# A change to a kernel

A Trainium2 kernel in Tile. Each change is traced through the code before it is run; then its result is given, and at the end why.

## The kernel

This version passes the check below. Parts that the changes do not touch are left out, as marked.

~~~python
from contextlib import ExitStack
import concourse.bass as bass
import concourse.tile as tile
from concourse import mybir
from concourse.masks import make_identity
from concourse._compat import with_exitstack
F32 = mybir.dt.float32
I32 = mybir.dt.int32
AF = mybir.ActivationFunctionType
ALU = mybir.AluOpType
AX = mybir.AxisListType
PSUM = bass.MemoryType.PSUM
DRAM = bass.MemoryType.DRAM
P = 128
NB = 4
NC = 4
NS = 16
# ... lines 18 to 24 stand in the diff
S_CW, S_CB, S_BDT, S_D, S_NW, S_AL, S_RS = 0, 16, 20, 24, 28, 30, 94
S_ALL = 95
@with_exitstack
def mamba_then_moe(ctx, tc, x, w_in, w_dt, w_bc, w_out, small, w_r, w1, b1, w2, b2, out, capacity=CAPACITY):
    nc = tc.nc
    B, L, DM = x.shape
    KM = DM // P
# ... lines 32 to 38 stand in the diff
    dram = ctx.enter_context(tc.tile_pool(name="dram", bufs=1, space=DRAM))
    x1_d = dram.tile([NTOK, DM], F32, tag="x1_d", name="x1_d")
    lg_d = dram.tile([NTOK, NE], F32, tag="lg_d", name="lg_d")
    ein_d = dram.tile([NSLOT, DM], F32, tag="ein_d", name="ein_d")
    eo_d = dram.tile([NSLOT, DM], F32, tag="eo_d", name="eo_d")
    const = ctx.enter_context(tc.tile_pool(name="const", bufs=1))
    ident = const.tile([P, P], F32, tag="ident", name="ident")
    make_identity(nc, ident)
    ones = const.tile([P, P], F32, tag="ones", name="ones")
    nc.gpsimd.memset(ones, 1.0)
    tri = const.tile([P, P], F32, tag="tri", name="tri")
    nc.gpsimd.memset(tri, 1.0)
    nc.gpsimd.affine_select(
        out=tri, in_=tri, compare_op=ALU.is_gt, fill=0.0, base=0,
        pattern=[[1, P]], channel_multiplier=-1,
    )
    desc = const.tile([P, NE], F32, tag="desc", name="desc")
    for e in range(NE):
        nc.gpsimd.memset(desc[:, e : e + 1], float(NE - e))
    eps_ln = const.tile([P, 1], F32, tag="eps_ln", name="eps_ln")
    nc.gpsimd.memset(eps_ln, 1e-5)
    gates = const.tile([P, 2, NT], F32, tag="gates", name="gates")
# ... lines 61 to 70 stand in the diff
        zr //= 2
    for i in range(NSLOT // (P * zr)):
        nc.sync.dma_start(
# ... lines 74 to 82 stand in the diff
        )
        def wide(v):
            return v.unsqueeze(2).to_broadcast([P, N, NE])
        descb = desc.unsqueeze(1).to_broadcast([P, N, NE])
        def small_tile(tag):
            return route.tile([P, N], F32, tag=tag, name=f"{tag}_{g}")
        def big_tile(tag):
            return route.tile([P, N, NE], F32, tag=tag, name=f"{tag}_{g}")
        red = small_tile("red")
        nc.vector.tensor_reduce(red, lg, AX.X, ALU.max)
        nc.vector.tensor_tensor(lg, lg, wide(red), ALU.subtract)
        nc.scalar.activation(lg, lg, AF.Exp)
        nc.vector.tensor_reduce(red, lg, AX.X, ALU.add)
        nc.vector.reciprocal(red, red)
        nc.vector.tensor_tensor(lg, lg, wide(red), ALU.mult)
        oh, top, e_of = [], [], []
        for k in range(2):
            pk = small_tile(f"pk{k}")
            nc.vector.tensor_reduce(pk, lg, AX.X, ALU.max)
            ok = big_tile(f"oh{k}")
            nc.vector.tensor_tensor(ok, lg, wide(pk), ALU.is_equal)
            nc.vector.tensor_tensor(ok, ok, descb, ALU.mult)
            mk = small_tile(f"mk{k}")
            nc.vector.tensor_reduce(mk, ok, AX.X, ALU.max)
            nc.vector.tensor_tensor(ok, ok, wide(mk), ALU.is_equal)
            if k == 0:
                nc.vector.scalar_tensor_tensor(lg, ok, -2.0, lg, ALU.mult, ALU.add)
            nc.vector.tensor_scalar(mk, mk, -1.0, float(NE), ALU.mult, ALU.add)
            oh.append(ok)
            top.append(pk)
            e_of.append(mk)
        nc.vector.tensor_tensor(red, top[0], top[1], ALU.add)
        nc.vector.reciprocal(red, red)
        both = big_tile("both")
        nc.vector.tensor_tensor(both, oh[0], oh[1], ALU.add)
        flat = both.rearrange("p i e -> p (i e)")
        within = ps_mm.tile([P, 512], F32, tag="mm", name=f"within_{g}")
        total = ps_mm.tile([P, 512], F32, tag="mm", name=f"total_{g}")
        nc.tensor.matmul(within[:, : N * NE], tri, flat, start=True, stop=True)
        nc.tensor.matmul(total[:, : N * NE], ones, flat, start=True, stop=True)
        tot = route.tile([P, NE, N], F32, tag="tot", name=f"tot_{g}")
        nc.vector.tensor_copy(
            tot.rearrange("p e i -> p i e"),
            total[:, : N * NE].rearrange("p (i e) -> p i e", e=NE),
        )
        keep_on = route.tile([P, NE, N], F32, tag="keep_on", name=f"keep_on_{g}")
        nc.vector.memset(keep_on, 1.0)
        nc.vector.memset(keep_on[:, :, 0:1], 0.0)
        incl = route.tile([P, NE, N], F32, tag="incl", name=f"incl_{g}")
        nc.vector.tensor_tensor_scan(
            incl.rearrange("p e i -> p (e i)"),
            keep_on.rearrange("p e i -> p (e i)"),
            tot.rearrange("p e i -> p (e i)"),
            0.0, ALU.mult, ALU.add,
        )
        nc.vector.tensor_tensor(tot, incl, tot, ALU.subtract)
        nc.vector.tensor_tensor(
            tot, tot, carry.unsqueeze(2).to_broadcast([P, NE, N]), ALU.add
        )
        nc.vector.tensor_tensor(carry, carry, incl[:, :, N - 1], ALU.add)
        pos = lg
        nc.vector.tensor_tensor(
            pos,
            within[:, : N * NE].rearrange("p (i e) -> p i e", e=NE),
            tot.rearrange("p e i -> p i e"),
            ALU.add,
        )
        slot_s = route.tile([P, 2, N], I32, tag="slot_s", name=f"slot_s_{g}")
        for k in range(2):
            nc.vector.tensor_tensor(oh[k], oh[k], pos, ALU.mult)
            pk = small_tile("place")
            nc.vector.tensor_reduce(pk, oh[k], AX.X, ALU.add)
            keep = small_tile("keep")
            nc.vector.tensor_scalar(keep, pk, float(capacity), None, ALU.is_lt)
            gk = small_tile("gk")
            nc.vector.tensor_tensor(gk, top[k], red, ALU.mult)
            nc.vector.tensor_tensor(gates[:, k, t0 : t0 + N], gk, keep, ALU.mult)
            nc.vector.tensor_tensor(pk, pk, keep, ALU.mult)
            nc.vector.scalar_tensor_tensor(
                pk, e_of[k], float(capacity), pk, ALU.mult, ALU.add
            )
            nc.vector.tensor_copy(slot_g[:, k, t0 : t0 + N], pk)
            nc.vector.tensor_scalar(
                keep, keep, -2.0 * NSLOT, 2.0 * NSLOT, ALU.mult, ALU.add
            )
            nc.vector.tensor_tensor(pk, pk, keep, ALU.add)
            nc.vector.tensor_copy(slot_s[:, k, :], pk)
        for i in range(N):
            row = rows.tile([P, DM], F32, tag="row", name=f"row_{g}_{i}")
            nc.sync.dma_start(out=row, in_=x1_d[(t0 + i) * P : (t0 + i + 1) * P, :])
            for k in range(2):
                nc.gpsimd.indirect_dma_start(
                    out=ein_d[:, :],
                    out_offset=bass.IndirectOffsetOnAxis(ap=slot_s[:, k, i : i + 1], axis=0),
                    in_=row,
                    in_offset=None,
                    bounds_check=NSLOT - 1,
                    oob_is_err=False,
                )
    with ExitStack() as mctx:
# ... lines 183 to 193 stand in the diff
        nc.sync.dma_start(out=w_in_sb, in_=w_in.rearrange("(k p) o -> p k o", p=P))
        w_dt_sb = wpool.tile([P, NC, NC * P], F32, tag="w_dt", name="w_dt_sb")
        nc.sync.dma_start(out=w_dt_sb, in_=w_dt.rearrange("(k p) o -> p k o", p=P))
        w_bc_sb = wpool.tile([P, NC, 48], F32, tag="w_bc", name="w_bc_sb")
        nc.sync.dma_start(out=w_bc_sb, in_=w_bc.rearrange("(k p) o -> p k o", p=P))
        w_out_sb = wpool.tile([P, NC, DM], F32, tag="w_out", name="w_out_sb")
# ... lines 200 to 205 stand in the diff
            return t
        r_dt = (0.1 - 0.001) / 2.0
        c_dt = (0.1 + 0.001) / 2.0
        k_dt = 0.5 / (r_dt + 1e-8)
        b_tanh = column(-c_dt * k_dt, "b_tanh")
# ... lines 211 to 283 stand in the diff
                for i in range(2):
                    o = 2 * half + i
                    for k in range(KM):
                        nc.tensor.matmul(
                            pp[:, i * S : (i + 1) * S],
                            w_in_sb[:, k, o * P : (o + 1) * P],
                            xnT[:, k * S : (k + 1) * S],
                            start=(k == 0), stop=(k == KM - 1),
# ... lines 292 to 299 stand in the diff
                    cut = sg[:, at : at + 2 * S]
                    nc.scalar.activation(cut, pp[:, : 2 * S], AF.Tanh, scale=0.5)
# ... lines 302 to 309 stand in the diff
                    c = 2 * half + i
                    for k in range(KCONV):
# ... lines 312 to 376 stand in the diff
                    c = 2 * half + i
                    for k in range(NC):
                        nc.tensor.matmul(
# ... lines 380 to 516 stand in the diff
                )
                pt = ps_mm.tile([P, 512], F32, tag="mm", name=f"pt_{nm}_{tt}")
                for k in range(KM):
# ... lines 520 to 526 stand in the diff
                    nc.tensor.matmul(
                        pl[:R, :NE], vT[:, k * R : (k + 1) * R], w_r_sb[:, k, :],
                        start=(k == 0), stop=(k == KM - 1),
# ... lines 530 to 570 stand in the diff
        wp = ectx.enter_context(tc.tile_pool(name="ew", bufs=2))
        hp = ectx.enter_context(tc.tile_pool(name="eh", bufs=2))
        ps_e = ectx.enter_context(tc.tile_pool(name="ps_e", bufs=4, space=PSUM))
        b1s = hp.tile([P, NE * NH], F32, tag="b1s", name="b1s", bufs=1)
        nc.sync.dma_start(out=b1s, in_=b1)
        for e in range(NE):
            w1s = wp.tile([P, KM, HF], F32, tag="w1s", name=f"w1s_{e}")
            nc.sync.dma_start(out=w1s, in_=w1[e].rearrange("(k p) h -> p k h", p=P))
            w2s = wp.tile([P, NH, DM], F32, tag="w2s", name=f"w2s_{e}")
            nc.scalar.dma_start(out=w2s, in_=w2[e].rearrange("(k p) o -> p k o", p=P))
            b2s = wp.tile([P, DM], F32, tag="b2s", name=f"b2s_{e}")
            nc.sync.dma_start(out=b2s, in_=b2[e].partition_broadcast(P))
            for t in range(capacity // blk):
                nm = f"{e}_{t}"
                at = e * capacity + t * blk
                xe = hp.tile([P, NSB, DM], F32, tag="xe", name=f"xe_{nm}", bufs=3)
                nc.sync.dma_start(
                    out=xe, in_=ein_d[at : at + blk, :].rearrange("(s p) d -> p s d", p=P)
                )
                xeT = hp.tile([P, KM, blk], F32, tag="xeT", name=f"xeT_{nm}")
                for k in range(KM):
                    pt = ps_mm.tile([P, 512], F32, tag="mm", name=f"ept_{nm}_{k}")
                    for s in range(NSB):
                        nc.tensor.transpose(
                            pt[:, s * P : (s + 1) * P], xe[:, s, k * P : (k + 1) * P], ident
                        )
                    nc.vector.tensor_copy(xeT[:, k, :], pt[:, :blk])
                hT = hp.tile([P, NH, blk], F32, tag="hT", name=f"hT_{nm}")
                for c in range(NH):
                    ph = ps_e.tile([P, 512], F32, tag="ph", name=f"ph_{nm}_{c}")
                    for k in range(KM):
                        nc.tensor.matmul(
                            ph[:, :blk], w1s[:, k, c * P : (c + 1) * P], xeT[:, k, :],
                            start=(k == 0), stop=(k == KM - 1),
                        )
                    bias = b1s[:, e * NH + c : e * NH + c + 1]
                    if c % 2:
                        nc.vector.tensor_scalar(hT[:, c, :], ph[:, :blk], bias, 0.0, ALU.add, ALU.max)
                    else:
                        nc.scalar.activation(hT[:, c, :], ph[:, :blk], AF.Relu, bias=bias)
                oe = hp.tile([P, NSB, DM], F32, tag="oe", name=f"oe_{nm}")
                for s in range(NSB):
                    po = ps_mm.tile([P, 512], F32, tag="mm", name=f"epo_{nm}_{s}")
                    for c in range(NH):
                        nc.tensor.matmul(
                            po[:, :DM], hT[:, c, s * P : (s + 1) * P], w2s[:, c, :],
                            start=(c == 0), stop=(c == NH - 1),
                        )
                    nc.vector.tensor_tensor(oe[:, s, :], po[:, :DM], b2s, ALU.add)
                nc.scalar.dma_start(
                    out=eo_d[at : at + blk, :].rearrange("(s p) d -> p s d", p=P), in_=oe
                )
    with tc.tile_pool(name="comb", bufs=4) as cp:
        for i in range(NT):
            row = cp.tile([P, DM], F32, tag="row1", name=f"row1_{i}")
            nc.sync.dma_start(out=row, in_=x1_d[i * P : (i + 1) * P, :])
            for k in range(2):
                got = cp.tile([P, DM], F32, tag=f"got{k}", name=f"got{k}_{i}")
                nc.gpsimd.indirect_dma_start(
# ... lines 630 to 636 left out
                nc.vector.scalar_tensor_tensor(
                    row, got, gates[:, k, i : i + 1], row, ALU.mult, ALU.add
                )
            st = cp.tile([P, 6], F32, tag="st2", name=f"st2_{i}")
            nc.vector.bn_stats(st, row)
            mv = cp.tile([P, 2], F32, tag="mv2", name=f"mv2_{i}")
            nc.vector.bn_aggr(mv, st)
            rs = cp.tile([P, 1], F32, tag="rs2", name=f"rs2_{i}")
            nc.scalar.activation(rs, mv[:, 1:2], AF.Sqrt, bias=eps_ln)
            nc.vector.reciprocal(rs, rs)
            nc.vector.tensor_scalar(row, row, mv[:, 0:1], rs, ALU.subtract, ALU.mult)
            nc.sync.dma_start(out=out[i * P : (i + 1) * P, :], in_=row)
def laid_out(i):
# ... lines 650 to 655 left out
    w_bc[:, :16] = w_b.T
    w_bc[:, 32:] = w_c.T
    rs = np.broadcast_to(np.asarray(i["L0_attn_residual_scale"]).reshape(1, 1), (P, 1))
    small = np.concatenate(
        [
# ... lines 661 to 666 left out
            rs,
# ... lines 668 to 671 left out
    return {
        "x": np.asarray(i["L0_attn_x"]),
        "w_in": np.asarray(i["L0_attn_W_in"]).T,
        "w_dt": np.asarray(i["L0_attn_W_dt"]).T,
        "w_bc": w_bc,
        "w_out": np.asarray(i["L0_attn_W_out"]).T,
        "small": small,
        "w_r": np.asarray(i["L0_ffn_w_router"]),
        "w1": np.asarray(i["L0_ffn_w1"]),
        "b1": b1.reshape(-1, P).T,
# ... lines 682 to 684 left out
def build(arrays, capacity=CAPACITY):
# ... lines 686 to 691 left out
    B, L, DM = arrays["x"].shape
    out = nc.dram_tensor("out_y", (B * L, DM), F32, kind="ExternalOutput").ap()
# ... lines 694 to 703 left out
~~~

## The check

Each version is built for the chip and then run in the instruction-level simulator with its race detector on. The run must end, and the outputs must be finite and agree with the reference within bounds. A version can fail by a data race, a semaphore race, a deadlock, NaN or inf, wrong values, a read of memory that it has not written, or a refusal by the build. The simulator fills memory that was never written with NaN and refuses most reads of bytes that still belong to an earlier tile. Tile gives a tile its slot at its first write; tiles of one tag take their slots in the order in which the code first writes them, while other ready work may be reordered; a deadlock over slots is found when the kernel is built.

## Change 1, to the kernel above

~~~diff
--- before.py
+++ after.py
@@ -18,7 +18,8 @@
 CN = NC * NS
 CH = 10
 KCONV = 4
-TW = 50
+SL = CH + 1
+TW = 20
 TM = TW + 1
 NE = 8
 CAPACITY = int(1.5 * 4 * 512 * 2 / NE)
@@ -32,7 +33,6 @@
     G = B // NB
     NTOK = B * L
     NT = NTOK // P
-    GT = NT // G
     HF = w1.shape[2]
     NH = HF // P
     NSLOT = NE * capacity
@@ -61,10 +61,8 @@
     slot_g = const.tile([P, 2, NT], I32, tag="slot_g", name="slot_g")
     carry = const.tile([P, NE], F32, tag="carry", name="carry")
     nc.gpsimd.memset(carry, 0.0)
-    route = ctx.enter_context(tc.tile_pool(name="route", bufs=1))
-    rows = ctx.enter_context(tc.tile_pool(name="rows", bufs=2))
-    ps_mm = ctx.enter_context(tc.tile_pool(name="ps_mm", bufs=4, space=PSUM))
-    zero = rows.tile([P, DM], F32, tag="row", name="zero")
+    ps_mm = ctx.enter_context(tc.tile_pool(name="ps_mm", bufs=2, space=PSUM))
+    zero = const.tile([P, DM], F32, tag="zero", name="zero")
     nc.gpsimd.memset(zero, 0.0)
     zr = NSLOT // P
     while zr > 16:
@@ -74,9 +72,9 @@
             out=ein_d[i * P * zr : (i + 1) * P * zr, :].rearrange("(p r) d -> p r d", p=P),
             in_=zero.unsqueeze(1).to_broadcast([P, zr, DM]),
         )
-    def routing(g):
-        N = GT
-        t0 = g * GT
+    def routing(g, route, rows):
+        N = NT // 2
+        t0 = g * N
         lg = route.tile([P, N, NE], F32, tag="lg", name=f"lg_{g}")
         nc.sync.dma_start(
             out=lg, in_=lg_d[t0 * P : (t0 + N) * P, :].rearrange("(i p) e -> p i e", p=P)
@@ -183,11 +181,13 @@
         wpool = mctx.enter_context(tc.tile_pool(name="wpool", bufs=1))
         big = mctx.enter_context(tc.tile_pool(name="big", bufs=1))
         pU = mctx.enter_context(tc.tile_pool(name="pU", bufs=3))
+        pW = mctx.enter_context(tc.tile_pool(name="pW", bufs=2))
         p1 = mctx.enter_context(tc.tile_pool(name="p1", bufs=1))
         p2 = mctx.enter_context(tc.tile_pool(name="p2", bufs=2))
         dbc = mctx.enter_context(tc.tile_pool(name="dbc", bufs=3, space=DRAM))
-        ps_y = mctx.enter_context(tc.tile_pool(name="ps_y", bufs=2, space=PSUM))
-        ps_n = mctx.enter_context(tc.tile_pool(name="ps_n", bufs=2, space=PSUM))
+        ps_u = mctx.enter_context(tc.tile_pool(name="ps_u", bufs=2, space=PSUM))
+        ps_y = mctx.enter_context(tc.tile_pool(name="ps_y", bufs=1, space=PSUM))
+        ps_n = mctx.enter_context(tc.tile_pool(name="ps_n", bufs=1, space=PSUM))
         sm = wpool.tile([P, S_ALL], F32, tag="sm", name="sm")
         nc.sync.dma_start(out=sm, in_=small)
         w_in_sb = wpool.tile([P, KM, 2 * NC * P], F32, tag="w_in", name="w_in_sb")
@@ -200,6 +200,11 @@
         nc.sync.dma_start(out=w_out_sb, in_=w_out.rearrange("(k p) o -> p k o", p=P))
         w_r_sb = wpool.tile([P, KM, NE], F32, tag="w_r", name="w_r_sb")
         nc.sync.dma_start(out=w_r_sb, in_=w_r.rearrange("(k p) o -> p k o", p=P))
+        brow = wpool.tile([2 * NC, P], F32, tag="brow", name="brow")
+        for i, at in enumerate((S_CB, S_BDT)):
+            nc.sync.dma_start(
+                out=brow[i * NC : (i + 1) * NC, :], in_=small[:, at : at + NC].rearrange("p o -> o p")
+            )
         def column(value, tag):
             t = wpool.tile([P, 1], F32, tag=tag, name=tag)
             nc.gpsimd.memset(t, value)
@@ -211,73 +216,94 @@
         b_one = column(1.0, "b_one")
         mhalf = wpool.tile([P, NB], F32, tag="mhalf", name="mhalf")
         nc.gpsimd.memset(mhalf, -0.5)
+        tiny = wpool.tile([1, NB], F32, tag="tiny", name="tiny")
+        nc.gpsimd.memset(tiny, 1e-18)
         bound = wpool.tile([P, P], F32, tag="bound", name="bound")
         nc.gpsimd.memset(bound, 1.0 / 400.0)
+        LS = (L - 1) % CH
+        masks = {}
+        for n in (CH, LS):
+            m = wpool.tile([B * n, B, CH], F32, tag=f"mask{n}", name=f"mask{n}")
+            nc.gpsimd.memset(m, 0.0)
+            nc.vector.tensor_copy(
+                m[:, :, :n], ident[: B * n, : B * n].rearrange("p (t b) -> p b t", b=B)
+            )
+            masks[n] = m
         a16 = wpool.tile([P, CN], F32, tag="a16", name="a16")
         nc.scalar.activation(a16, sm[:, S_AL : S_AL + CN], AF.Tanh, scale=0.5 / (5.0 + 1e-8))
         nc.scalar.activation(a16, a16, AF.Exp, scale=10.0)
         nc.vector.tensor_scalar(a16, a16, -0.5 / (8.0 + 1e-8), None, ALU.mult)
-        hcb = wpool.tile([P, NC], F32, tag="hcb", name="hcb")
-        nc.vector.tensor_scalar(hcb, sm[:, S_CB : S_CB + NC], 0.5, None, ALU.mult)
         scl = wpool.tile([P, 1], F32, tag="scl", name="scl")
         nc.vector.tensor_scalar(scl, sm[:, S_RS : S_RS + 1], -1.0, 80.0, ALU.mult, ALU.min)
         nc.scalar.activation(scl, scl, AF.Exp)
         nc.vector.tensor_scalar(scl, scl, 1.0, None, ALU.add)
         nc.vector.reciprocal(scl, scl)
-        nc.vector.tensor_scalar(scl, scl, 0.25, None, ALU.mult)
+        nc.vector.tensor_scalar(scl, scl, 0.125, None, ALU.mult)
+        nc.vector.tensor_scalar(w_dt_sb, w_dt_sb, 0.5, None, ALU.mult)
+        nc.vector.tensor_scalar(w_bc_sb[:, :, 0:32], w_bc_sb[:, :, 0:32], 0.25, None, ALU.mult)
+        nc.vector.tensor_scalar(w_bc_sb[:, :, 32:48], w_bc_sb[:, :, 32:48], 0.5, None, ALU.mult)
         taps = wpool.tile([P, NC * KCONV, P], F32, tag="taps", name="taps")
         for i in range(NC * KCONV):
             nc.vector.tensor_scalar(taps[:, i, :], ident, sm[:, S_CW + i : S_CW + i + 1], None, ALU.mult)
-        NDA = 2
+        dgs = wpool.tile([P, NC, P], F32, tag="dgs", name="dgs")
+        for c in range(NC):
+            nc.vector.tensor_scalar(
+                dgs[:, c, :], ident, sm[:, S_D + c : S_D + c + 1], 0.5, ALU.mult, ALU.mult
+            )
+        NDA = 8
         dAs = []
         for i in range(NDA):
-            d = big.tile([P, CN, NB, CH + 1], F32, tag=f"dA{i}", name=f"dA{i}")
-            nc.vector.memset(d[:, :, :, 0:1], 0.0)
+            d = big.tile([P, NS * NB, SL], F32, tag=f"dA{i}", name=f"dA{i}")
+            nc.vector.memset(d[:, :, 0:1], 0.0)
             dAs.append(d)
-        n_chunks = 0
+        n_dA = 0
+        cst = []
+        for i in range(2):
+            t = wpool.tile([NS, TW // CH, G, NB, SL], F32, tag=f"cst{i}", name=f"cst{i}")
+            nc.vector.memset(t, 0.0)
+            cst.append(t)
         windows = [(tb, min(TM, L - tb), min(TW, L - tb)) for tb in range(0, L, TW)]
         def view(t, n, T):
-            return t[:, : n * NB * T].rearrange("p (c b t) -> p c b t", c=n, b=NB)
-        def stage_a(g, w, xb_before):
+            return t[:, : n * B * T].rearrange("p (c t b) -> p c t b", c=n, b=B)
+        def stage_a(w, xb_before):
             tb, T, ny = windows[w]
-            S = NB * T
-            nm = f"{g}_{w}"
+            S = B * T
+            nm = f"{w}"
             r = {"xt": []}
-            R = 2 * T
             ptr = ps_mm.tile([P, 512], F32, tag="mm", name=f"ptr_{nm}")
-            for tt in range(2):
-                xt = p2.tile([2 * TM, DM], F32, tag="xt", name=f"xt_{nm}_{tt}", bufs=4)
-                for bi in range(2):
-                    b = g * NB + 2 * tt + bi
-                    nc.sync.dma_start(out=xt[bi * T : (bi + 1) * T, :], in_=x[b, tb : tb + T, :])
+            for lo in range(0, S, P):
+                R = min(P, S - lo)
+                xt = p2.tile([P, DM], F32, tag="xt", name=f"xt_{nm}_{lo}", bufs=4)
+                nc.sync.dma_start(
+                    out=xt[:R],
+                    in_=x[:, tb + lo // B : tb + (lo + R) // B, :].rearrange("b t d -> t b d"),
+                )
                 r["xt"].append(xt)
-                xn = p2.tile([2 * TM, DM], F32, tag="xn", name=f"xn_{nm}_{tt}")
-                ss = p2.tile([P, 1], F32, tag="ss", name=f"ss_{nm}_{tt}")
+                xn = p2.tile([P, DM], F32, tag="xn", name=f"xn_{nm}_{lo}", bufs=1)
+                ss = p2.tile([P, 1], F32, tag="ss", name=f"ss_{nm}_{lo}")
                 nc.scalar.activation(xn[:R], xt[:R], AF.Square, accum_out=ss[:R])
                 nc.gpsimd.tensor_scalar(ss[:R], ss[:R], 1.0 / DM, 1e-6, ALU.mult, ALU.add)
                 nc.gpsimd.tensor_tensor(ss[:R], ss[:R], mhalf[:R, 0:1], ALU.pow)
                 nc.vector.tensor_scalar(xn[:R], xt[:R], ss[:R], None, ALU.mult)
                 for k in range(KM):
                     nc.tensor.transpose(
-                        ptr[:, k * S + tt * R : k * S + (tt + 1) * R],
+                        ptr[:, k * S + lo : k * S + lo + R],
                         xn[:R, k * P : (k + 1) * P],
                         ident[:R, :R],
                     )
-            xnT = p1.tile([P, KM * NB * TM], F32, tag="xnT", name=f"xnT_{nm}")
+            xnT = p1.tile([P, KM * B * TM], F32, tag="xnT", name=f"xnT_{nm}")
             for k in range(KM):
                 nc.scalar.activation(
                     xnT[:, k * S : (k + 1) * S], ptr[:, k * S : (k + 1) * S], AF.Copy,
                     scale=sm[:, S_NW + k : S_NW + k + 1],
                 )
-            xb = p2.tile([P, NC, NB, KCONV - 1 + TM], F32, tag="xb", name=f"xb_{nm}")
+            xb = p1.tile([P, NC, (KCONV - 1 + TM) * B], F32, tag="xb", name=f"xb_{nm}")
+            hist = (KCONV - 1) * B
             if xb_before is None:
-                nc.gpsimd.memset(xb[:, :, :, 0 : KCONV - 1], 0.0)
+                nc.gpsimd.memset(xb[:, :, 0:hist], 0.0)
             else:
-                nc.gpsimd.tensor_copy(
-                    xb[:, :, :, 0 : KCONV - 1], xb_before[:, :, :, TW : TW + KCONV - 1]
-                )
-            r["xb"] = xb
-            sg = p2.tile([P, NC * NB * TM], F32, tag="sg", name=f"sg_{nm}")
+                nc.gpsimd.tensor_copy(xb[:, :, 0:hist], xb_before)
+            sg = p2.tile([P, NC * B * TM], F32, tag="sg", name=f"sg_{nm}")
             r["sg"] = sg
             for half in range(NC):
                 pp = ps_mm.tile([P, 512], F32, tag="mm", name=f"pp_{nm}_{half}")
@@ -292,8 +318,8 @@
                         )
                 if half < NC // 2:
                     nc.scalar.copy(
-                        xb[:, 2 * half : 2 * half + 2, :, KCONV - 1 : KCONV - 1 + T],
-                        view(pp, 2, T),
+                        xb[:, 2 * half : 2 * half + 2, hist : hist + S],
+                        pp[:, : 2 * S].rearrange("p (c x) -> p c x", c=2),
                     )
                 else:
                     at = (half - NC // 2) * 2 * S
@@ -302,8 +328,11 @@
                     nc.vector.scalar_tensor_tensor(
                         cut, cut, 1.0, pp[:, : 2 * S], ALU.add, ALU.mult
                     )
-            xh = p1.tile([P, NC * NB * TM], F32, tag="xh_dt", name=f"xh_{nm}")
-            xc = p1.tile([P, NC * NB * TM], F32, tag="xc", name=f"xc_{nm}")
+            if w + 1 < len(windows):
+                r["xb"] = p2.tile([P, NC, hist], F32, tag="xh", name=f"xh_{nm}")
+                nc.gpsimd.tensor_copy(r["xb"], xb[:, :, TW * B : TW * B + hist])
+            xc = p2.tile([P, NC * B * TM], F32, tag="xc", name=f"xc_{nm}")
+            r["xc"] = xc
             for half in range(2):
                 pc = ps_mm.tile([P, 512], F32, tag="mm", name=f"pc_{nm}_{half}")
                 for i in range(2):
@@ -312,65 +341,40 @@
                         nc.tensor.matmul(
                             pc[:, i * S : (i + 1) * S],
                             taps[:, c * KCONV + k, :],
-                            xb[:, c, :, k : k + T],
-                            start=(k == 0), stop=(k == KCONV - 1),
+                            xb[:, c, k * B : k * B + S],
+                            start=(k == 0), stop=False,
                         )
-                for i in range(2):
-                    c = 2 * half + i
-                    nc.scalar.activation(
-                        xh[:, c * S : (c + 1) * S], pc[:, i * S : (i + 1) * S], AF.Identity,
-                        scale=0.5, bias=hcb[:, c : c + 1],
-                    )
-            nc.scalar.activation(xc[:, : NC * S], xh[:, : NC * S], AF.Tanh)
-            nc.vector.scalar_tensor_tensor(
-                xc[:, : NC * S], xc[:, : NC * S], 1.0, xh[:, : NC * S], ALU.add, ALU.mult
-            )
+                    nc.tensor.matmul(
+                        pc[:, i * S : (i + 1) * S], brow, ident[: 2 * NC, c : c + 1].to_broadcast([2 * NC, S]),
+                        start=False, stop=True,
+                    )
+                cut = xc[:, half * 2 * S : (half + 1) * 2 * S]
+                nc.scalar.activation(cut, pc[:, : 2 * S], AF.Tanh, scale=0.5)
+                nc.vector.scalar_tensor_tensor(cut, cut, 1.0, pc[:, : 2 * S], ALU.add, ALU.mult)
             full = [j for j in range(0, ny, CH) if T - 1 - j >= CH]
             nf = len(full)
             nch = (ny + CH - 1) // CH
             pb = ps_mm.tile([P, 512], F32, tag="mm", name=f"pb_{nm}")
             for k in range(NC):
                 nc.tensor.matmul(
-                    pb[:48, :S], w_bc_sb[:, k, :], xc[:, k * S : (k + 1) * S],
+                    pb[:NS, :S], w_bc_sb[:, k, 32:48], xc[:, k * S : (k + 1) * S],
                     start=(k == 0), stop=(k == NC - 1),
                 )
-            pbv = pb[:, :S].rearrange("p (b t) -> p b t", b=NB)
-            bcs = p2.tile([48, TW // CH, NB, CH], F32, tag="bcs", name=f"bcs_{nm}")
+            pbv = pb[:NS, :S].rearrange("p (t g b) -> p g b t", g=G, b=NB)
+            cs = cst[w % 2]
             if nf < nch:
-                nc.vector.memset(bcs, 0.0)
-            for lo, shift, have in ((0, 1, T - 1), (32, 0, ny)):
-                if nf:
-                    nc.scalar.copy(
-                        bcs[lo : lo + NS, :nf].rearrange("p j b t -> p b j t"),
-                        pbv[lo : lo + NS, :, shift : shift + nf * CH].rearrange(
-                            "p b (j t) -> p b j t", t=CH
-                        ),
-                    )
-                if nf < nch:
-                    rest = have - nf * CH
-                    nc.scalar.copy(
-                        bcs[lo : lo + NS, nf, :, :rest],
-                        pbv[lo : lo + NS, :, shift + nf * CH : shift + nf * CH + rest],
-                    )
-            bc_d = dbc.tile([TW // CH, 2, NS, NB * CH], F32, tag="bc_d", name=f"bc_d_{nm}")
-            for i, lo in enumerate((0, 32)):
+                nc.vector.memset(cs[:, nf:nch], 0.0)
+            for j in range(nch):
+                have = min(CH, ny - j * CH)
+                nc.scalar.copy(cs[:, j, :, :, :have], pbv[:, :, :, j * CH : j * CH + have])
+            c_d = dbc.tile([TW // CH, G, NS, NB * SL], F32, tag="c_d", name=f"c_d_{nm}")
+            for g in range(G):
                 nc.sync.dma_start(
-                    out=bc_d[:nch, i].rearrange("j n x -> n j x"),
-                    in_=bcs[lo : lo + NS, :nch].rearrange("p j b t -> p j (b t)"),
-                )
-            r["bc_d"] = bc_d
-            if w == 0:
-                b0 = p1.tile([NS, NB], F32, tag="b0", name=f"b0_{nm}")
-                nc.scalar.copy(b0, pbv[:NS, :, 0])
-                b0_d = dbc.tile([NS, NB], F32, tag="b0_d", name=f"b0_d_{nm}")
-                nc.sync.dma_start(out=b0_d, in_=b0)
-                b0b = p1.tile([P, NS, NB], F32, tag="b0b", name=f"b0b_{nm}")
-                nc.sync.dma_start(
-                    out=b0b.rearrange("p n b -> p (n b)"),
-                    in_=b0_d.rearrange("n b -> (n b)").partition_broadcast(P),
-                )
-                r["b0"] = b0b
-            dt = p1.tile([P, NC * NB * TM], F32, tag="xh_dt", name=f"dt_{nm}")
+                    out=c_d[:nch, g].rearrange("j n x -> n j x"),
+                    in_=cs[:, :nch, g].rearrange("p j b t -> p j (b t)"),
+                )
+            r["c_d"] = c_d
+            dt = p1.tile([P, NC * B * TM], F32, tag="dt", name=f"dt_{nm}")
             for half in range(2):
                 pd = ps_mm.tile([P, 512], F32, tag="mm", name=f"pd_{nm}_{half}")
                 for i in range(2):
@@ -380,137 +384,196 @@
                             pd[:, i * S : (i + 1) * S],
                             w_dt_sb[:, k, c * P : (c + 1) * P],
                             xc[:, k * S : (k + 1) * S],
-                            start=(k == 0), stop=(k == NC - 1),
+                            start=(k == 0), stop=False,
                         )
-                for i in range(2):
-                    c = 2 * half + i
-                    nc.vector.tensor_scalar(
-                        dt[:, c * S : (c + 1) * S], pd[:, i * S : (i + 1) * S],
-                        sm[:, S_BDT + c : S_BDT + c + 1], 30.0, ALU.add, ALU.min,
-                    )
+                    nc.tensor.matmul(
+                        pd[:, i * S : (i + 1) * S], brow,
+                        ident[: 2 * NC, NC + c : NC + c + 1].to_broadcast([2 * NC, S]),
+                        start=False, stop=True,
+                    )
+                nc.vector.tensor_scalar(
+                    dt[:, half * 2 * S : (half + 1) * 2 * S], pd[:, : 2 * S], 30.0, None, ALU.min
+                )
             dta = dt[:, : NC * S]
             nc.scalar.activation(dta, dta, AF.Exp)
             nc.scalar.activation(dta, dta, AF.Ln, bias=b_one)
             nc.scalar.activation(dta, dta, AF.Tanh, scale=k_dt, bias=b_tanh)
             nc.vector.tensor_scalar(dta, dta, 2.0 * r_dt, c_dt, ALU.mult, ALU.add)
-            dtx = p2.tile([P, NC * NB * TM], F32, tag="dtx", name=f"dtx_{nm}")
+            dtx = p1.tile([P, NC * B * TM], F32, tag="dtx", name=f"dtx_{nm}")
             nc.gpsimd.tensor_tensor(dtx[:, : NC * S], dta, xc[:, : NC * S], ALU.mult)
-            q = p2.tile([P, NC * NB * TM], F32, tag="q", name=f"q_{nm}")
+            r.update(dt=dt, dtx=dtx)
+            if w == 0:
+                r["first"] = outer(r, T, 0, 1, "first")
+            r["outer"] = [
+                outer(r, T, j * CH + 1, min(CH, T - 1 - j * CH), f"{nm}_{j}") for j in range(nch)
+            ]
+            return r
+        def outer(r, T, t0, n, nm):
+            K = B * n
+            pT = ps_mm.tile([P, 512], F32, tag="mm", name=f"pT_{nm}")
             for c in range(NC):
-                cut = slice(c * S, (c + 1) * S)
-                nc.vector.scalar_tensor_tensor(
-                    q[:, cut], xc[:, cut], sm[:, S_D + c : S_D + c + 1], sg[:, cut],
-                    ALU.mult, ALU.mult,
-                )
-            r.update(dt=dt, dtx=dtx, q=q)
-            return r
-        def stage_tanh(g, w, r):
+                at = (c * T + t0) * B
+                nc.tensor.transpose(
+                    pT[:K, c * P : (c + 1) * P], r["dtx"][:, at : at + K], ident
+                )
+            dT = p2.tile([B * CH, NC * P], F32, tag="dT", name=f"dT_{nm}", bufs=2)
+            nc.scalar.copy(dT[:K], pT[:K])
+            pB = ps_mm.tile([P, 512], F32, tag="mm", name=f"pB_{nm}")
+            for c in range(NC):
+                at = (c * T + t0) * B
+                nc.tensor.matmul(
+                    pB[:K, :NS], r["xc"][:, at : at + K], w_bc_sb[:, c, 0:NS],
+                    start=(c == 0), stop=(c == NC - 1),
+                )
+            bds = []
+            for g in range(G):
+                if n == 1:
+                    mask, q = ident[:K, g * NB : (g + 1) * NB], NB
+                else:
+                    q = NB * CH
+                    mask = masks[n][:, g * NB : (g + 1) * NB, :].rearrange("p b t -> p (b t)")
+                bd = p2.tile([B * CH, NS, NB * CH], F32, tag="bd", name=f"bd_{nm}_{g}", bufs=3)
+                bv = bd.rearrange("p n x -> p (n x)")[:K, : NS * q].rearrange(
+                    "p (n x) -> p n x", n=NS
+                )
+                nc.vector.tensor_tensor(
+                    bv,
+                    pB[:K, :NS].unsqueeze(2).to_broadcast([K, NS, q]),
+                    mask.unsqueeze(1).to_broadcast([K, NS, q]),
+                    ALU.mult,
+                )
+                bds.append(bd)
+            return (dT, bds, K)
+        def stage_tanh(w, r):
             tb, T, ny = windows[w]
-            S = NB * T
-            th = big.tile([P, CN * NB * TM], F32, tag="th", name=f"th_{g}_{w}")
+            n = min(TW, T - 1)
+            th = big.tile([P, CN, B * TW], F32, tag="th", name=f"th_{w}")
             for cn in range(CN):
-                c = cn // NS
+                at = (cn // NS * T + 1) * B
                 nc.scalar.activation(
-                    th[:, cn * S : (cn + 1) * S], r["dt"][:, c * S : (c + 1) * S], AF.Tanh,
+                    th[:, cn, : B * n], r["dt"][:, at : at + B * n], AF.Tanh,
                     scale=a16[:, cn : cn + 1],
                 )
             return th
         def factor(h_last, nm):
-            sq = p2.tile([P, NB, CN], F32, tag="sq", name=f"sq_{nm}", bufs=1)
-            nc.vector.tensor_tensor(sq.rearrange("p b x -> p x b"), h_last, h_last, ALU.mult)
-            part = p2.tile([P, NB], F32, tag="part", name=f"part_{nm}")
-            nc.vector.tensor_reduce(part, sq, AX.X, ALU.add)
-            pn = ps_n.tile([P, NB], F32, tag="pn", name=f"pn_{nm}")
-            nc.tensor.matmul(pn, bound, part, start=True, stop=True)
+            sq = p2.tile([P, CN, NB], F32, tag="sq", name=f"sq_{nm}", bufs=1)
+            nc.scalar.activation(sq, h_last, AF.Square)
+            pn = ps_n.tile([P, NS + 1, NB], F32, tag="pn", name=f"pn_{nm}")
+            for c in range(NC):
+                nc.tensor.matmul(
+                    pn[:, :NS, :], bound, sq[:, c * NS : (c + 1) * NS, :],
+                    start=(c == 0), stop=False,
+                )
+            nc.tensor.matmul(pn[:, 0, :], ones[0:1, :], tiny, start=False, stop=True)
             f = p2.tile([P, NB], F32, tag="f", name=f"f_{nm}")
-            nc.vector.tensor_scalar(f, pn, 1e-18, None, ALU.add)
+            nc.vector.tensor_reduce(
+                f, pn[:, :NS, :].rearrange("p n b -> p b n"), AX.X, ALU.add
+            )
             nc.gpsimd.tensor_tensor(f, f, mhalf, ALU.pow)
-            return f
+            nc.tensor.matmul(pn[:, NS, :], ident, f, start=True, stop=True)
+            return pn[:, NS, :]
         def chunk(g, w, r, th, j, state):
-            nonlocal n_chunks
+            nonlocal n_dA
             tb, T, ny = windows[w]
             nm = f"{g}_{w}_{j}"
             t0 = j * CH
             ty = min(CH, ny - t0)
             su = min(CH, T - 1 - t0)
             last = tb + t0 + ty == L
-            thv = view(th, CN, T)
-            dtxv = view(r["dtx"], NC, T)
-            bct = p2.tile([P, 2, NS, NB, CH], F32, tag="bct", name=f"bct_{nm}")
+            n = min(TW, T - 1)
+            thv = th[:, :, : B * n].rearrange("p x (t b) -> p x b t", b=B)
+            dT, bds, K = r["outer"][j]
+            bd = bds[g].rearrange("p n x -> p (n x)")
+            cb = p2.tile([P, NS * NB * SL], F32, tag="cb", name=f"cb_{nm}", bufs=3)
             nc.sync.dma_start(
-                out=bct.rearrange("p i n b t -> p (i n b t)"),
-                in_=r["bc_d"][j].rearrange("i n x -> (i n x)").partition_broadcast(P),
+                out=cb, in_=r["c_d"][j, g].rearrange("n x -> (n x)").partition_broadcast(P)
             )
-            dA = dAs[n_chunks % NDA]
-            n_chunks += 1
-            U = pU.tile([P, CN, NB, CH + 1], F32, tag="U", name=f"U_{nm}")
-            if su < CH:
-                nc.gpsimd.memset(dA[:, :, :, 1 + su :], 0.0)
-                nc.gpsimd.memset(U[:, :, :, 1 + su :], 0.0)
-            nc.scalar.activation(
-                dA[:, :, :, 1 : 1 + su], thv[:, :, :, t0 + 1 : t0 + 1 + su], AF.Exp, scale=16.0
-            )
+            U = pU.tile([P, CN, NB, SL], F32, tag="U", name=f"U_{nm}")
+            h_last, f = state
             for c in range(NC):
-                nc.gpsimd.tensor_tensor(
-                    U[:, c * NS : (c + 1) * NS, :, 1 : 1 + su],
-                    dtxv[:, c, :, t0 + 1 : t0 + 1 + su].unsqueeze(1).to_broadcast([P, NS, NB, su]),
-                    bct[:, 0, :, :, :su],
-                    ALU.mult,
-                )
-            h_last, f = state
-            nc.vector.scalar_tensor_tensor(
-                U[:, :, :, 0],
-                f.unsqueeze(1).to_broadcast([P, CN, NB]), 1.0, h_last,
-                ALU.min, ALU.mult,
-            )
-            flatU = U.rearrange("p x b t -> p (x b t)")
-            nc.vector.tensor_tensor_scan(
-                flatU, dA.rearrange("p x b t -> p (x b t)"), flatU, 0.0, ALU.mult, ALU.add
-            )
+                dA = dAs[n_dA % NDA]
+                n_dA += 1
+                if su < CH:
+                    nc.gpsimd.memset(dA[:, :, 1 + su :], 0.0)
+                dAv = dA.rearrange("p (n b) t -> p n b t", b=NB)
+                nc.scalar.activation(
+                    dAv[:, :, :, 1 : 1 + su],
+                    thv[:, c * NS : (c + 1) * NS, g * NB : (g + 1) * NB, t0 : t0 + su],
+                    AF.Exp, scale=16.0,
+                )
+                u = ps_u.tile([P, 1024], F32, tag="u", name=f"u_{nm}_{c}")
+                at = 512 - NS * NB * SL // 2
+                uf = u[:, at : at + NS * NB * SL]
+                uv = uf.rearrange("p (x t) -> p x t", t=SL)
+                half = NS * NB // 2
+                for i in range(2):
+                    nc.tensor.matmul(
+                        uv[:, i * half : (i + 1) * half, 1:],
+                        dT[:K, c * P : (c + 1) * P],
+                        bd[:K, i * half * CH : (i + 1) * half * CH],
+                        start=True, stop=True,
+                    )
+                nc.vector.scalar_tensor_tensor(
+                    uv[:, :, 0].rearrange("p (n b) -> p n b", b=NB),
+                    f.unsqueeze(1).to_broadcast([P, NS, NB]), 1.0,
+                    h_last[:, c * NS : (c + 1) * NS, :],
+                    ALU.min, ALU.mult,
+                )
+                nc.vector.tensor_tensor_scan(
+                    U[:, c * NS : (c + 1) * NS].rearrange("p x b t -> p (x b t)"),
+                    dA.rearrange("p x t -> p (x t)"), uf, 0.0, ALU.mult, ALU.add,
+                )
             if not last:
                 h_last = U[:, :, :, su]
                 state = (h_last, factor(h_last, nm))
+            W = pW.tile([P, CN, NB, SL], F32, tag="W", name=f"W_{nm}")
             for c in range(NC):
-                cut = U[:, c * NS : (c + 1) * NS, :, 0:ty]
-                nc.vector.tensor_tensor(cut, cut, bct[:, 1, :, :, :ty], ALU.mult)
+                nc.gpsimd.tensor_tensor(
+                    W[:, c * NS : (c + 1) * NS].rearrange("p x b t -> p (x b t)"),
+                    U[:, c * NS : (c + 1) * NS].rearrange("p x b t -> p (x b t)"),
+                    cb, ALU.mult,
+                )
             py = ps_y.tile([P, 512], F32, tag="py", name=f"py_{nm}")
             pyv = py[:, : NC * NB * ty].rearrange("p (c b t) -> p c b t", c=NC, b=NB)
-            Uc = U.rearrange("p (c n) b t -> p c n b t", n=NS)
+            Wc = W.rearrange("p (c n) b t -> p c n b t", n=NS)
             for n in range(NS):
                 nc.tensor.matmul(
-                    pyv, ident, Uc[:, :, n, :, 0:ty], start=(n == 0), stop=(n == NS - 1)
-                )
-            sgv = view(r["sg"], NC, T).rearrange("p c b t -> p (c b) t")[:, :, t0 : t0 + ty]
-            nc.vector.tensor_tensor(
-                sgv, sgv, pyv.rearrange("p c b t -> p (c b) t"), ALU.mult
-            )
+                    pyv, ident, Wc[:, :, n, :, 0:ty], start=(n == 0), stop=False,
+                )
+            xcv = view(r["xc"], NC, T).rearrange("p c t b -> p c b t")
+            for c in range(NC):
+                nc.tensor.matmul(
+                    pyv[:, c], dgs[:, c, :], xcv[:, c, g * NB : (g + 1) * NB, t0 : t0 + ty],
+                    start=False, stop=(c == NC - 1),
+                )
+            sgv = view(r["sg"], NC, T)[:, :, t0 : t0 + ty, g * NB : (g + 1) * NB]
+            nc.vector.tensor_tensor(sgv, sgv, pyv.rearrange("p c b t -> p c t b"), ALU.mult)
             return state
-        def stage_out(g, w, r):
+        def stage_out(w, r):
             tb, T, ny = windows[w]
-            S = NB * T
-            R = 2 * T
-            nm = f"{g}_{w}"
-            z, q = r["sg"], r["q"]
-            nc.gpsimd.tensor_tensor(z[:, : NC * S], z[:, : NC * S], q[:, : NC * S], ALU.add)
-            for tt in range(2):
-                xt = r["xt"][tt]
+            S = B * T
+            nm = f"{w}"
+            z = r["sg"]
+            for i, lo in enumerate(range(0, B * ny, P)):
+                R = min(P, B * ny - lo)
+                tt = f"{lo}"
+                xt = r["xt"][i]
                 po = ps_mm.tile([P, 512], F32, tag="mm", name=f"po_{nm}_{tt}")
                 for c in range(NC):
                     nc.tensor.matmul(
-                        po[:R, :DM], z[:, c * S + tt * R : c * S + (tt + 1) * R], w_out_sb[:, c, :],
+                        po[:R, :DM], z[:, c * S + lo : c * S + lo + R], w_out_sb[:, c, :],
                         start=(c == 0), stop=(c == NC - 1),
                     )
-                v = p2.tile([2 * TM, DM], F32, tag="v", name=f"v_{nm}_{tt}")
+                v = p2.tile([P, DM], F32, tag="v", name=f"v_{nm}_{tt}")
                 nc.vector.scalar_tensor_tensor(
                     v[:R], po[:R, :DM], scl[:R], xt[:R], ALU.mult, ALU.add
                 )
-                nc.gpsimd.tensor_tensor(v[:R], v[:R], xt[:R], ALU.add)
                 st = p2.tile([P, 6], F32, tag="st", name=f"st_{nm}_{tt}")
                 nc.vector.bn_stats(st[:R], v[:R])
                 mv = p2.tile([P, 2], F32, tag="mv", name=f"mv_{nm}_{tt}")
                 nc.vector.bn_aggr(mv[:R], st[:R])
                 rs = p2.tile([P, 1], F32, tag="rs", name=f"rs_{nm}_{tt}")
-                nc.gpsimd.tensor_scalar(rs[:R], mv[:R, 1:2], 1e-5, None, ALU.add)
+                nc.gpsimd.tensor_scalar(rs[:R], mv[:R, 1:2], 0.25e-5, None, ALU.add)
                 nc.gpsimd.tensor_tensor(rs[:R], rs[:R], mhalf[:R, 0:1], ALU.pow)
                 nc.vector.tensor_scalar(
                     v[:R], v[:R], mv[:R, 0:1], rs[:R], ALU.subtract, ALU.mult
@@ -520,7 +583,7 @@
                     nc.tensor.transpose(
                         pt[:, k * R : (k + 1) * R], v[:R, k * P : (k + 1) * P], ident[:R, :R]
                     )
-                vT = p2.tile([P, KM * 2 * TM], F32, tag="vT", name=f"vT_{nm}_{tt}", bufs=1)
+                vT = p2.tile([P, KM * P], F32, tag="vT", name=f"vT_{nm}_{tt}", bufs=1)
                 nc.scalar.copy(vT[:, : KM * R], pt[:, : KM * R])
                 pl = ps_mm.tile([P, 512], F32, tag="mm", name=f"pl_{nm}_{tt}")
                 for k in range(KM):
@@ -530,41 +593,46 @@
                     )
                 lgt = p2.tile([P, NE], F32, tag="lgt", name=f"lgt_{nm}_{tt}")
                 nc.scalar.copy(lgt[:R], pl[:R, :NE])
-                for bi in range(2):
-                    at = (g * NB + 2 * tt + bi) * L + tb
-                    nc.sync.dma_start(out=x1_d[at : at + ny, :], in_=v[bi * T : bi * T + ny, :])
-                    nc.sync.dma_start(out=lg_d[at : at + ny, :], in_=lgt[bi * T : bi * T + ny, :])
+                at, to = tb + lo // B, tb + (lo + R) // B
+                nc.sync.dma_start(
+                    out=x1_d.rearrange("(b t) d -> t b d", b=B)[at:to], in_=v[:R]
+                )
+                nc.sync.dma_start(
+                    out=lg_d.rearrange("(b t) e -> t b e", b=B)[at:to], in_=lgt[:R]
+                )
         def first_state(g, r):
-            tb, T, ny = windows[0]
-            u0 = p1.tile([P, CN, NB], F32, tag="u0", name=f"u0_{g}")
-            dtxv = view(r["dtx"], NC, T)
+            dT, bds, K = r["first"]
+            U = pU.tile([P, CN, NB, SL], F32, tag="U", name=f"U_{g}_first")
+            u0 = U[:, :, :, 0]
+            pu = ps_mm.tile([P, 512], F32, tag="mm", name=f"pu_{g}")
+            bd = bds[g].rearrange("p n x -> p (n x)")
             for c in range(NC):
-                nc.gpsimd.tensor_tensor(
-                    u0[:, c * NS : (c + 1) * NS, :],
-                    dtxv[:, c, :, 0].unsqueeze(1).to_broadcast([P, NS, NB]),
-                    r["b0"],
-                    ALU.mult,
-                )
+                nc.tensor.matmul(
+                    pu[:, c * NS * NB : (c + 1) * NS * NB], dT[:K, c * P : (c + 1) * P],
+                    bd[:K, : NS * NB], start=True, stop=True,
+                )
+            nc.vector.tensor_copy(
+                u0, pu[:, : CN * NB].rearrange("p (x b) -> p x b", b=NB)
+            )
             return (u0, factor(u0, f"{g}_first"))
-        todo = [(g, w) for g in range(G) for w in range(len(windows))]
-        r = stage_a(*todo[0], None)
-        state = None
-        for i, (g, w) in enumerate(todo):
-            th = stage_tanh(g, w, r)
-            if w == 0:
-                state = first_state(g, r)
+        r = stage_a(0, None)
+        states = [first_state(g, r) for g in range(G)]
+        for w in range(len(windows)):
+            th = stage_tanh(w, r)
             nch = (windows[w][2] + CH - 1) // CH
             coming = None
             for j in range(nch):
-                state = chunk(g, w, r, th, j, state)
-                if j == 0 and i + 1 < len(todo):
-                    nxt = todo[i + 1]
-                    coming = stage_a(*nxt, r["xb"] if nxt[1] else None)
-            stage_out(g, w, r)
+                for g in range(G):
+                    states[g] = chunk(g, w, r, th, j, states[g])
+                if j == 0 and w + 1 < len(windows):
+                    coming = stage_a(w + 1, r["xb"])
+            stage_out(w, r)
             r = coming
-            if w == len(windows) - 1 and g < G - 1:
-                routing(g)
-    routing(G - 1)
+    with ExitStack() as rctx:
+        route = rctx.enter_context(tc.tile_pool(name="route", bufs=2))
+        rows = rctx.enter_context(tc.tile_pool(name="rows", bufs=4))
+        for g in range(2):
+            routing(g, route, rows)
     blk = next(n for n in (512, 384, 256, 128) if capacity % n == 0)
     NSB = blk // P
     with ExitStack() as ectx:
~~~

### Trace

1. Diff, in order.
 - Constants: `SL`=11, `TW`=20, `TM`=21. `GT` goes.
 - `ps_mm` drops from 4 to 2 buffers. `zero` moves to `const`. `routing` takes its pools as arguments, with N=NT//2.
 - Pools: `pW` (2) and `ps_u` (2) are added; `ps_y` and `ps_n` drop to 1.
 - Constants: `brow`, `tiny`, `masks`, `dgs`, eight `dA`, two `cst`; weights are prescaled.
 - `stage_a` covers all B at once, t-major; `xh` carries history; biases arrive by matmul; C goes through `c_d`.
 - New `outer`: tags `mm` (`pT`, `pB`), `dT` (2), `bd` (3).
 - `stage_tanh`, `factor` (PSUM `pn`), `chunk` (PSUM `u`, `cb`, `W`), `stage_out` and `first_state` (`pu`, tag `mm`) are rewritten. Routing moves to the end.

2. Sizes. `S_NW` spans columns 28 to 30, so KM=2 and DM=256. B is not printed. If the `4 * 512` in `CAPACITY` is the token count, B*L=2048. `pp[:, : 2 * S]` with S=21B must fit 512 columns, so B is 4 or 8 as a multiple of NB. Merging groups, and the old `if w == len(windows) - 1 and g < G - 1`, serve a purpose only at G above 1. B=8, G=2, L=256 is taken first.

3. PSUM banks: `ps_mm` 2, `ps_u` two tiles of 4 KiB = 4 banks, `ps_y` 1, `ps_n` 1: 8 in all, exactly full. In `u`, at=512-352=160; rows 0..31 end at 512 and rows 32..63 run 512..864. Each matmul output stays in one bank, which the Trainium skill's PSUM page requires. The later `ps_e` opens after `mctx` closes: 2+4=6.

4. SBUF in bytes per partition, B=8, NT=16, 32-byte padding.
 - const: 2912.
 - wpool: 384+8192+8192+768+4096+64+512+64+32+32+512+640+256+32+8192+2048+1408=35424.
 - big: 22528+40960=63488. pU 33792. pW 22528.
 - p1: 1344+3072+2688+2688=9792.
 - p2: xt 4096, xn 1024, ss 64, sg 5376, xh 768, xc 5376, dT 4096, bd 7680, sq 1024, f 64, cb 8448, v 2048, st/mv/rs 192, vT 1024, lgt 64 = 41344.
 - Sum 209280 against about 208 KiB. It fits with about 3,500 to spare, and that tight fit agrees with B=8.

5. `xb` history: `r["xb"]` copies columns TW*B to TW*B+24, that is steps 17..19 of the window, the three before the next. Does the next `xb` (p1, one buffer) overwrite too early? The carry is a separate tile, and the copy is a tracked reader.

6. Group flags in `pc`: chunk c runs k=0 with start, then the `brow` matmul with stop. The second c starts in the same bank on other columns after the first has finished, so clearing bits there loses nothing. `pn` uses start on columns 0..63 and adds `tiny` to column 0 before stop. The later `ident` matmul into row NS starts its own columns once the accumulation is complete; the data of the others stay.

7. `stage_a(0)` for w=0: T=21, ny=20, nch=2. Calls in code order: `outer(r, T, 0, 1, "first")`, then `outer` for j=0 (t0=1, n=10) and j=1 (t0=11, n=10). All three come before `first_state`, and before any `chunk`. First writes by tag:
 - `mm`: pT_first, pB_first, pT_0, pB_0, pT_1, pB_1, then pu_0, pu_1.
 - `dT`: first, 0, 1 (two slots).
 - `bd`: first_g0, first_g1, 0_g0, 0_g1, 1_g0, 1_g1 (three slots).

8. Question: can six `bd` tiles pass through three slots? `bd` 0_g1 needs a release of first_g0, first_g1 or 0_g0. The `first` pair is read only by the matmuls into `pu` in `first_state`; 0_g0 is read only by `chunk(0, 0, ...)`, whose starting state comes from `first_state`. So, as `ps_u` has two buffers for that chunk's four `u` tiles, 0_g1 waits for `pu_0`.

9. Could `pu_0` be scheduled ahead? It has tag `mm`, whose tiles are first written in code order, so pT_1 and pB_1 must precede it.
 - pT_1 can take the slot pT_0 leaves, since `dT` 0 has the second `dT` slot.
 - pB_1 then needs a release of pB_0 or pT_1.
 - pB_0 is read by `bv` for g=0 and g=1; the g=1 write is 0_g1, which waits for `pu_0`.
 - pT_1 is released after `nc.scalar.copy(dT[:K], pT[:K])` into `dT` 1, which needs a `dT` slot. `dT` first is held for `pu_0` and `pu_1`; `dT` 0 is held for `chunk`.
 Both `mm` slots are therefore held by tiles waiting for `pu_0`, and `pu_0` waits behind pB_1 for one of them. The circle closes, whichever ready work is picked.

10. Is the circle escaped if G=1? Then `bd` is first, 0, 1 in three slots; pB_0 frees, pB_1 enters and frees, and `pu_0` takes that slot. No deadlock at B=4. But with L=512 the last window has tb=500, T=12, and j=1 gives n=1. The branch `if n == 1` then fills only 64 columns of `bd`, while `chunk` reads `bd[:K, i * half * CH : ...]` up to 640. That would be a read of stale or unwritten bytes. At L=256, LS=5 avoids this branch.

11. Steady state at G=2: `stage_a(w + 1)` is issued after chunk j=0. Its `bd` tiles wait on `chunk(·, w, ..., 1, ·)`, which uses `u`, `pn` and `py` but no `mm` tile, so those slots move. The jam belongs to the opening, where `first_state` itself needs `mm`.

12. Last window at L=256: tb=240, T=ny=16, su=5. `masks[5]` zeroes columns beyond 5, and the `dA` tail is cleared by memset, so the scan reads defined data. `cs[:, nf:nch]` is cleared before the partial copy. `W` reads the unused tail of `U`, which the full scan wrote.

13. Routing after the loop: `x1_d` and `lg_d` are written through tracked DRAM tiles, so moving the reads keeps their dependence. GpSimd instructions do not read PSUM: `U`, `cb` and the `f` they take are in SBUF.

14. Ranking. The slot cycle among `mm`, `bd` and `dT` at the first window holds on every schedule for G=2, and would be found when the kernel is built, before any value is computed. The remaining doubt is B, which the printed lines do not state; at B=4 a stale `bd` read would be expected instead. Forecast: deadlock.

Verdict before the run: it deadlocks (chance of passing: 5 in 100).

### Result

The version deadlocked.

~~~text
DeadlockException: Deadlock detected!
Tile xt_2_0_1158 (needed by I-1159, InstDMACopy from kernel.py::277) is waiting for a slot of tag 'xt' of pool 'p2' (bufs=4); all of that tag's slots are held by xt_0_0_214, xt_0_128_224, xt_1_0_620, xt_1_128_630.
Tile xn_1_128_632 (needed by I-634, InstActivation from kernel.py::284) is waiting for a slot of tag 'xn' of pool 'p2' (bufs=1); all of that tag's slots are held by xn_1_0_622.
Tile cb_1_0_1_840 (needed by I-841, InstDMACopy from kernel.py::488) is waiting for a slot of tag 'cb' of pool 'p2' (bufs=3); all of that tag's slots are held by cb_0_0_0_487, cb_0_0_1_774, cb_1_0_0_553.
Tile bd_0_0_1_366 (needed by I-367, InstTensorTensor from kernel.py::439) is waiting for a slot of tag 'bd' of pool 'p2' (bufs=3); all of that tag's slots are held by bd_0_0_0_364, bd_first_0_348, bd_first_1_350.
Tile pB_0_1_375 (needed by I-376, InstMatmult from kernel.py::424) is waiting for a slot of tag 'mm' of pool 'ps_mm' (bufs=2); all of that tag's slots are held by pB_0_0_359, pT_0_1_368.
Tile dT_0_1_373 (needed by I-374, InstTensorCopy from kernel.py::420) is waiting for a slot of tag 'dT' of pool 'p2' (bufs=2); all of that tag's slots are held by dT_0_0_357, dT_first_341.
Tile u_0_0_0_2_503 (needed by I-504, InstMatmult from kernel.py::510) is waiting for a slot of tag 'u' of pool 'ps_u' (bufs=2); all of that tag's slots are held by u_0_0_0_0_491, u_0_0_0_1_497.
If the tiles on a line above must be live at the same time, raise bufs= for their tag or give some of them another tag.
  line 769, in kernel: nc = build(arrays)
  line 762, in build: with tile.TileContext(nc) as tc:
~~~

## Trying a fix

Steps 8 and 9 found this: `bd_0_0_1` waits behind `bd_first_0` and `bd_first_1`, `dT_0_1` behind `dT_first`, and `pB_0_1` behind `pB_0_0` and `pT_0_1`, which keeps `pu_0` out of tag `mm`. `first_state` must therefore precede the window's two `outer` calls.

~~~diff
--- before.py
+++ after.py
@@ -405,4 +405,5 @@
             if w == 0:
                 r["first"] = outer(r, T, 0, 1, "first")
+                r["states"] = [first_state(g, r) for g in range(G)]
             r["outer"] = [
                 outer(r, T, j * CH + 1, min(CH, T - 1 - j * CH), f"{nm}_{j}") for j in range(nch)
@@ -617,5 +618,5 @@
             return (u0, factor(u0, f"{g}_first"))
         r = stage_a(0, None)
-        states = [first_state(g, r) for g in range(G)]
+        states = r["states"]
         for w in range(len(windows)):
             th = stage_tanh(w, r)
~~~

The `pu` tiles now precede `pT_0_0`, so the first `bd` pair and `dT_first` are released. `bd_0_1_1` then waits only for chunk `0_0_0`, which needs no `mm` tile. The single `pn` slot passes from group 0 to group 1 after that chunk's reads. No bytes are added. In later windows `pB` may hold one `mm` slot while `stage_out` uses the other. Values and races, never reached before, are the main risk. Chance of passing: 74 in 100.

The patched version passed the check.

The run confirms that the reordered code builds and passes; it was not run on a chip. The patch cures the fault by code order, with the `bd` and `dT` buffer counts kept. It gives up only that the `pT` and `pB` tiles of chunks 0 and 1 may be written ahead of `pu`. "must therefore precede" is too strong: smaller tiles under tags of their own for the `first` results would, by the counts, also break the circle.

## Why change 1 failed

As the check states, tiles of one tag are first written in code order, so a consumer's own tile can stand behind a tile that waits for that consumer. Before the change this could not happen here: `first_state` multiplied `r["dtx"]` by `r["b0"]` on GpSimd into `u0`. `b0` and `u0` had tags of their own, and that product took no `mm` tile.

On a chip. The build stops while the instructions are being ordered, so no program exists and nothing reaches a chip.

The trace in hindsight. Step 9 decided it, on the tag order of step 7.

Step 2 draws too much from the column limit in "must fit 512 columns, so B is 4 or 8": 42B fits 512 at B=12 as well (504). The guessed 2048 tokens exclude 12, and so does the slice ending in `tb + (lo + R) // B`, which at B=12 gives 120 rows for a tile of 128. The message settles G=2, hence B=8: `xt_0_128` needs S above 128, and `bd_0_0_0` follows `bd_first_1` directly.

Step 6 is wrong in "adds `tiny` to column 0": `pn[:, 0, :]` is NB=4 columns, 0 to 3, one for each batch entry of the group; its conclusion stands.

Step 11 is incomplete in "wait on `chunk(·, w, ..., 1, ·)`": the last `bd` of the next window waits on that window's own first chunk. The patched version keeps this part and passed.

The n=1 read of step 10 was posed for G=1 and L=512; its lines remain in the patched version, and the passing run does not bear on those sizes.

To carry over. When a Tile change lets a helper produce several results in small shared pools before the first is consumed, list each tag's first writes in code order and check that the consumer's own tile does not stand behind a tile waiting for that consumer.
